# A change to a kernel

A Trainium2 kernel in raw Bass. Each change is traced through the code before it is run; then its result is given, and at the end why.

## The inputs

From the reference program:

~~~python
kernel_name = 'mk_adj_resnorm_d1_adj_r2_b0c785'
_drawn_inputs = setup_inputs
def setup_inputs(seed: int=0):
    np.random.seed(seed)
    _w = jnp.asarray
    def _rec_inputs():
        import jax
        import jax.numpy as jnp
        _gk = jax.random.key(seed)
        x = -0.0005207 + 1.001 * jax.random.normal(jax.random.fold_in(_gk, 1), (4096, 128), jnp.float32)
        _a = jax.random.bernoulli(jax.random.fold_in(_gk, 2), 0.00390625, (4096, 4096))
        _a = jnp.logical_or(_a, jnp.swapaxes(_a, -1, -2))
        _a = jnp.logical_or(_a, jnp.eye(4096, dtype=bool))
        adj = _a.astype(jnp.int32)
        return (x, adj)
    x, adj = _rec_inputs()
    def _L0_gnn_setup():
        import jax, jax.numpy as jnp
        import numpy as np
        N = 4096
        IN_CH = 128
        HID = 128
        NEG_INF = -1000000000.0
        key = jax.random.key(seed)
        ks = jax.random.split(key, 7)
        inlayer = jax.random.normal(ks[0], (N, IN_CH), dtype=jnp.float32)
        adj_mat = jax.random.randint(ks[1], (N, N), 0, 2, dtype=jnp.int32)
        s0 = (6.0 / (IN_CH + HID)) ** 0.5
        s1 = (6.0 / (HID + 1)) ** 0.5
        W = jax.random.uniform(ks[2], (HID, IN_CH), jnp.float32, -s0, s0)
        w1 = jax.random.uniform(ks[3], (1, HID), jnp.float32, -s1, s1)
        b1 = jax.random.uniform(ks[4], (1,), jnp.float32, -s1, s1)
        w2 = jax.random.uniform(ks[5], (1, HID), jnp.float32, -s1, s1)
        b2 = jax.random.uniform(ks[6], (1,), jnp.float32, -s1, s1)
        return {'inlayer': inlayer, 'adj_mat': adj_mat, 'W': W, 'w1': w1, 'b1': b1, 'w2': w2, 'b2': b2}
    _L0_gnn_all = _L0_gnn_setup()
    _L0_gnn_in = {k: v for k, v in _L0_gnn_all.items() if k in ('W', 'w1', 'b1', 'w2', 'b2')}
    del _L0_gnn_all
    return {'x': x, 'adj': adj, 'L0_gnn_W': _L0_gnn_in['W'], 'L0_gnn_w1': _L0_gnn_in['w1'], 'L0_gnn_b1': _L0_gnn_in['b1'], 'L0_gnn_w2': _L0_gnn_in['w2'], 'L0_gnn_b2': _L0_gnn_in['b2']}
def setup_inputs(seed=0):
    import zlib
    import numpy as np
    out = dict(_drawn_inputs(seed))
    spreads = {}
    factors = {}
    for name, (base, spread) in spreads.items():
        noise = np.random.default_rng([zlib.crc32(name.encode()), seed]).standard_normal(out[name].shape)
        drawn = base * np.exp(spread * noise) if base else spread * noise
        out[name] = jnp.asarray(drawn.astype(out[name].dtype))
    for name, factor in factors.items():
        out[name] = (out[name] * factor).astype(out[name].dtype)
    return out
~~~

## The kernel

This version passes the check below. Parts that the changes do not touch are left out, as marked.

~~~python
from contextlib import ExitStack
import concourse.bass as bass
from concourse import mybir
ALU = mybir.AluOpType
ACT = mybir.ActivationFunctionType
F32 = mybir.dt.float32
F16 = mybir.dt.float16
BF16 = mybir.dt.bfloat16
FP8 = mybir.dt.float8e5
I32 = mybir.dt.int32
U32 = mybir.dt.uint32
I8 = mybir.dt.int8
AX_X = mybir.AxisListType.X
P = 128
SQ = 32
NEG_SLOPE = 0.01
NEG_INF = 1.0e9
EPS = 1.0e-5
SCALE = 64.0
LOW = 2048.0
TINY = 2.0 ** -60
F2_SPAN = 13.8
F_ABS = 31.0
X_MAX = 510.0
X_MIN = 0.25
EDGE = -68.0
MINUS = 0x3C3C3C3C
PLUS = 0x80808080
def gat_kernel(nc, x, adj, W, w1, b1, w2, b2, out):
    N, D = x.shape
    NT = N // P
    QT = 4
    NQ = NT // QT
    A = P // SQ
    JA = N // A
    NK = JA // SQ
    KB = 4
    NB = NK // KB
    G = P // SQ
    DV = D + 1
    BCH = 4
    CN = NK // BCH
    NXB = NK // KB
    TB = G * JA
    adj_v = adj.rearrange("(t s g) (a c) -> t a s g c", s=SQ, g=G, a=A)
    x_cols = x.rearrange("(a b r k) d -> a r b (k d)", a=A, b=NB, r=SQ)
    x_g = x.rearrange("(t s g) d -> g s t d", s=SQ, g=G)
    out_g = out.rearrange("(q c s g) d -> q g s c d", c=QT, s=SQ, g=G)
    adj_g = adj.rearrange("(t s g) j -> t g s j", s=SQ, g=G)
    with ExitStack() as ctx:
        def sb(name, shape, dt):
            return ctx.enter_context(nc.sbuf_tensor(name, shape, dt))
        def sem(name):
            return ctx.enter_context(nc.semaphore(name))
# ... lines 55 to 60 left out
        xn = sb("xn", [P, NT, D], F32)
# ... lines 62 to 93 left out
        gst = sb("gst", [P, 4], F32)
        rng = sb("rng", [P, 4], F32)
        flag = sb("flag", [P, 1], I32)
        nF2 = sb("nF2", [P, 1], F32)
        be = sb("be", [P, NK], F32)
# ... lines 99 to 120 left out
        ps = ctx.enter_context(nc.psum_tensor("ps", [P, 8, 512], F32))
        STAT_BANK = (3, 7)
        FIRST = 2
        ORDER = (1, 0, 2, 3)
# ... lines 125 to 127 left out
        b12_made = sem("b12_made")
        b12_ready = sem("b12_ready")
        f2l_act = sem("f2l_act")
        gram_made = sem("gram_made")
        den_step = sem("den_step")
        xl_in = [sem(f"xl_in{i}") for i in range(BCH)]
        xn_in = sem("xn_in")
        nat_in = [sem(f"nat_in{i}") for i in range(QT)]
        ident_zero = sem("ident_zero")
        same_step = sem("same_step")
        consts_ready = sem("consts_ready")
        pick_ready = sem("pick_ready")
        v_made = sem("v_made")
# ... lines 141 to 148 left out
        f1_made = sem("f1_made")
# ... lines 150 to 159 left out
        gst_ready = sem("gst_ready")
        nF2_ready = sem("nF2_ready")
        rng_step = sem("rng_step")
# ... lines 163 to 177 left out
        cast_done = sem("cast_done")
# ... lines 179 to 202 left out
        flag_ready = sem("flag_ready")
# ... lines 204 to 216 left out
                       (("sp", nc.sync), ("pe", nc.tensor), ("dve", nc.vector), ("pool", nc.gpsimd))}
        def xl_chunk(h):
            return xl.rearrange("p (n d) -> p n d", n=NK)[:, h * CN:(h + 1) * CN, :]
        EARLY = 4
        AHEAD = 3
        block = ctx.enter_context(nc.Block())
        def fast(eng):
            eng.wait_ge(flag_ready, 1)
            return eng.value_load(flag[0:1, 0:1], min_val=0, max_val=1)
        def apart(eng):
            eng.sem_inc(steps_begun[eng.engine], 1)
        def load_x(eng, a, h):
            bs = slice(h * NB // BCH, (h + 1) * NB // BCH)
            eng.dma_start(xl[a * SQ:(a + 1) * SQ, :].rearrange("r (b n) -> r b n", b=NB)[:, bs],
                          x_cols[a][:, bs]).then_inc(xl_in[h], 16)
        def load_part(eng, t, c, a):
            dst = nat[a * SQ:(a + 1) * SQ, c, :].rearrange("s (g c) -> s g c", g=G)
            eng.dma_start(dst, adj_v[t, a]).then_inc(nat_in[c], 16)
        def store_last(eng, c, w, g):
            eng.dma_start(out_g[NQ - 1, g][:, c:c + w],
                          post[g * SQ:(g + 1) * SQ, 1, 0, c:c + w, 0:D]).then_inc(last_stored, 16)
        @block.sync
        def _(sp):
            def load_near(t, c):
                for a in range(A // 2):
                    load_part(sp, t, c, a)
            def load_tile(q, c):
                sp.wait_ge(cast_done, QT * q + c - QT + 1)
                apart(sp)
                load_near(QT * q + c, c)
            sp.dma_start(wsb[:, :], W).then_inc(w_in, 16)
            for h in range(BCH):
                for a in range(A // 2):
                    load_x(sp, a, h)
            for t in range(QT):
                load_near(t, t)
            for c in range(AHEAD):
                load_tile(1, c)
            go = fast(sp)
            with sp.If(go):
                def load_quad(q, first=0):
                    for c in range(first, QT):
                        load_tile(q, c)
                load_quad(1, first=AHEAD)
                load_quad(2)
                load_quad(3)
                with sp.Fori(2, NQ // 2) as turn:
                    load_quad(2 * turn)
                    load_quad(2 * turn + 1)
                sp.wait_ge(out_ready, NQ - 1)
                for g in range(G):
                    sp.dma_start(out_g[NQ - 2, g], ybt[g * SQ:(g + 1) * SQ, 0]).then_inc(last_stored, 16)
                for i, (c, w) in enumerate(((0, 2), (2, 1))):
                    sp.wait_ge(last_ready, i + 1)
                    for g in range(G):
                        store_last(sp, c, w, g)
                sp.wait_ge(tile_ready, 1)
                for g in range(G // 2):
                    store_last(sp, QT - 1, 1, g)
                sp.wait_ge(out_stored[0], 16 * G * (NQ // 2 - 1))
                sp.wait_ge(out_stored[1], 16 * G * (NQ // 2 - 1))
                sp.wait_ge(last_stored, 16 * G * 4)
            with sp.Else():
                for c in range(QT):
                    sp.wait_ge(nat_in[c], 16 * A * (2 if c < AHEAD else 1))
                sp.wait_ge(cast_done, EARLY)
                with sp.Fori(0, NQ) as q:
                    for c in range(QT):
                        for g in range(G):
                            sp.dma_start(nat[g * SQ:(g + 1) * SQ, 0, :], adj_g[QT * q + c, g]).then_inc(g_adj_in, 16)
                        sp.wait_ge(g_out_ready, QT * q + c + 1)
                        apart(sp)
                        for g in range(G):
                            sp.dma_start(out_g[q, g][:, c],
                                         ybt[g * SQ:(g + 1) * SQ, 1, 0, :]).then_inc(g_stored, 16)
                        sp.wait_ge(g_stored, 16 * G * (QT * q + c + 1))
                        apart(sp)
            sp.nop()
        @block.gpsimd
        def _(pool):
# ... lines 297 to 307 left out
            pool.affine_select(out=same[:, :], in_=same[:, :], compare_op=ALU.is_ge, fill=0.0, base=0,
                               pattern=[[-SQ, A], [0, SQ]], channel_multiplier=1).then_inc(same_step, 1)
            pool.wait_ge(same_step, 2)
            pool.affine_select(out=same[:, :], in_=same[:, :], compare_op=ALU.is_ge, fill=0.0, base=SQ - 1,
                               pattern=[[SQ, A], [0, SQ]], channel_multiplier=-1).then_inc(consts_ready, 1)
            for i, m in enumerate((1, 0)):
                pool.wait_ge(den_hi[m], 1)
                pool.tensor_scalar(dlow[:, m], btv[m][:, :, D], -LOW, None, ALU.mult).then_inc(den_step, 1)
                pool.wait_ge(den_step, i + 1)
                pool.wait_ge(cs_ready[m], 1)
                pool.tensor_tensor(btv[m][:, :, DV + D], dlow[:, m], cs[:, m, :], ALU.add).then_inc(den_ready[m], 1)
            pool.wait_ge(f1_made, 2)
            pool.wait_ge(cast_done, 2)
            for g in range(G):
                pool.dma_start(xn[g * SQ:(g + 1) * SQ, :, :], x_g[g]).then_inc(xn_in, 16)
            pool.wait_ge(f1n_ready, G)
            pool.wait_ge(gst_ready, 2)
            pool.tensor_scalar(gsum[:, :], f1n[:, :], gst[:, 0:1], None, ALU.add).then_inc(row_step, 1)
            pool.tensor_scalar(ea[:, 1, :], f1n[:, :], NEG_SLOPE, None, ALU.mult).then_inc(row_step, 1)
            pool.wait_ge(row_step, 2)
            pool.tensor_scalar(mrow[:, :], gsum[:, :], 0.0, NEG_SLOPE, ALU.min, ALU.mult).then_inc(row_step, 1)
            pool.tensor_scalar(ea[:, 0, :], gsum[:, :], 0.0, None, ALU.max).then_inc(row_step, 1)
            pool.wait_ge(row_step, 4)
            pool.tensor_tensor(mrow[:, :], mrow[:, :], ea[:, 0, :], ALU.add).then_inc(row_step, 1)
            pool.wait_ge(row_step, 5)
            pool.tensor_tensor(ea[:, 0, :], gsum[:, :], mrow[:, :], ALU.subtract)
            pool.tensor_tensor(ea[:, 1, :], ea[:, 1, :], mrow[:, :], ALU.subtract).then_inc(ea_ready, 1)
            pool.tensor_tensor(rng[:, 0:1], gst[:, 0:1], gst[:, 1:2], ALU.add).then_inc(rng_step, 1)
            pool.tensor_scalar(rng[:, 1:2], gst[:, 0:1], gst[:, 1:2], None, ALU.max).then_inc(rng_step, 1)
            pool.wait_ge(rng_step, 2)
            pool.tensor_tensor(rng[:, 1:2], rng[:, 1:2], gst[:, 2:3], ALU.add).then_inc(rng_step, 1)
            pool.tensor_scalar(rng[:, 0:1], rng[:, 0:1], F2_SPAN, None, ALU.is_le).then_inc(rng_step, 1)
            pool.tensor_scalar(rng[:, 2:3], gst[:, 3:4], (SCALE * X_MAX) ** 2, None, ALU.is_le).then_inc(rng_step, 1)
            pool.tensor_scalar(rng[:, 3:4], gst[:, 3:4], (SCALE * X_MIN) ** 2 * N, None, ALU.is_ge).then_inc(rng_step, 1)
            pool.wait_ge(rng_step, 6)
            pool.tensor_scalar(rng[:, 1:2], rng[:, 1:2], F_ABS, None, ALU.is_le).then_inc(rng_step, 1)
            pool.tensor_tensor(rng[:, 2:3], rng[:, 2:3], rng[:, 3:4], ALU.mult).then_inc(rng_step, 1)
            pool.wait_ge(rng_step, 8)
            pool.tensor_tensor(rng[:, 0:1], rng[:, 0:1], rng[:, 1:2], ALU.mult).then_inc(rng_step, 1)
            pool.wait_ge(rng_step, 9)
            pool.tensor_scalar(flag[:, :], rng[:, 0:1], rng[:, 2:3], None, ALU.mult).then_inc(flag_ready, 1)
            go = fast(pool)
            with pool.If(go):
                def rows(q, s):
                    pool.wait_ge(mv_ready, q + 1)
                    apart(pool)
                    pool.tensor_scalar(nmr[:, s], mv[:, s, :, 0], -1.0, None, ALU.mult)
                    pool.tensor_scalar(vpe[:, :], mv[:, s, :, 1], EPS, None, ALU.add).then_inc(pool_step, 1)
                    pool.wait_ge(pool_step, 2 * q + 1)
                    pool.tensor_tensor(rstd[:, s], vpe[:, :], mhalf[:, :], ALU.pow).then_inc(pool_step, 1)
                    pool.wait_ge(pool_step, 2 * q + 2)
                    pool.tensor_tensor(nmr[:, s], nmr[:, s], rstd[:, s], ALU.mult).then_inc(rstd_ready, 1)
                def store(q, s):
                    pool.wait_ge(out_ready, q + 1)
                    apart(pool)
                    for g in range(G):
                        pool.dma_start(out_g[q, g], ybt[g * SQ:(g + 1) * SQ, s]).then_inc(out_stored[s], 16)
                rows(0, 0)
                with pool.Fori(1, NQ // 2) as turn:
# ... lines 367 to 390 left out
        def _(act):
# ... lines 392 to 399 left out
            def load_far(t, c):
                for a in range(A // 2, A):
                    load_part(act, t, c, a)
            def signs(t, c, between={}):
                for g in range(G):
                    ins = act.activation(sgn[:, c, g * JA:(g + 1) * JA], f2b[:, :], ACT.Sign,
                                         bias=nf1l[:, bass.ds(G * t + g, 1)], scale=-1.0)
                    if g in between:
                        between[g]()
                ins.then_inc(sign_ready, 1)
            def xT_out(b):
                act.wait_ge(x_turned, b + 1)
                act.activation(xT[:, b * 512:(b + 1) * 512], ps[:, 4 + b % 2, :], ACT.Copy,
                               accum_out=xt8[:, b:b + 1]).then_inc(xT_ready, 1)
            def f2_copy():
                act.wait_ge(f1_made, 1)
                act.activation(f2l[:, 0:KB], ps[:, 0, FIRST * KB:FIRST * KB + KB], ACT.Copy).then_inc(f2l_act, 1)
            def f2_sums(i, n0):
                act.wait_ge(xv_ready, i + 1)
                for n in range(n0, n0 + KB):
                    at = ((i - 1) * KB + n - n0) * D
                    ins = act.activation(junk[:, at:at + D], xv[:, n * D:(n + 1) * D], ACT.Copy,
                                         accum_out=f2l[:, n:n + 1])
                ins.then_inc(f2l_act, 1)
            def scales(m, src):
                act.wait_ge(exp_ready, 2 - m)
                act.activation(cs[:, m, :], src[:, :], ACT.Copy, scale=SCALE * LOW).then_inc(cs_ready[m], 1)
                act.activation(btv[m][:, :, D], src[:, :], ACT.Copy, scale=SCALE).then_inc(den_hi[m], 1)
            def scale_act(h):
                act.wait_ge(cs_ready[0], 1)
                act.wait_ge(table_ready[1], h + 1)
                for i in range(CN):
                    ins = act.activation(ybuf[:, h, i], xl_chunk(h)[:, i], ACT.Copy,
                                         scale=cs[:, 0, h * CN + i:h * CN + i + 1])
                ins.then_inc(y_act, 1)
            def rows_out():
                act.wait_ge(nf1_made, 2)
                for g in range(G):
                    rows = slice(g * SQ, (g + 1) * SQ)
                    act.activation(f1n[rows, :], ps[rows, 6, 128:256].rearrange("p (t g) -> p t g", g=G)[:, :, g],
                                   ACT.Copy, scale=-1.0).then_inc(f1n_ready, 1)
                act.activation(nf1l[:, FIRST * KB:], ps[:, 6, 128 + FIRST * KB:256], ACT.Copy).then_inc(nf1l_ready, 1)
                act.wait_ge(xsum_made, 1)
                act.activation(xeps[:, 0:D], ps[:, 0, 0:D], ACT.Copy, scale=LOW * TINY / N).then_inc(xeps_ready, 1)
            def split_x(m, h):
                if m == 1:
                    act.wait_ge(y_ready[1], h + 1)
                elif h == 0:
                    act.wait_ge(y_act, 1)
                else:
                    act.wait_ge(y_ready[0], h)
                act.activation(btv[m][:, h * CN:(h + 1) * CN, 0:D], ybuf[:, h], ACT.Copy,
                               scale=1.0 / LOW).then_inc(hi_ready[m], 1)
# ... lines 453 to 503 left out
            with act.If(go):
                def ahead(q, c, n, loaded=False):
                    t, slot = QT * q + c + n, (c + n) % QT
                    act.wait_ge(comb_done, t - QT + 1)
                    if not loaded:
                        load_far(t, slot)
                    signs(t, slot)
                def evacuate(q, s, c):
                    act.wait_ge(sums_made, QT * q + c + 1)
                    if c == 0 and not (isinstance(q, int) and q < 2):
                        act.wait_ge(total_ready, q - 1)
                    for m in range(2):
                        ins = act.activation(post[:, s, m, c, :], ps[:, 2 * c + m, 0:2 * DV], ACT.Copy,
                                             scale=ac[:, m, bass.ds(QT * q + c, 1)])
                    ins.then_inc(sums_out, 1)
                def normalise(q, s):
                    act.wait_ge(rstd_ready, q + 1)
                    for c in range(QT):
                        ins = act.activation(ybt[:, s, c, :], ybt[:, s, c, :], ACT.Identity,
                                             bias=nmr[:, s, c:c + 1], scale=rstd[:, s, c:c + 1])
                    ins.then_inc(out_ready, 1)
                LEAD = 6
                def quad(q, s, leads=(LEAD,) * QT):
                    for c in range(QT):
                        if c < len(leads):
                            ahead(q, c, leads[c])
                        evacuate(q, s, c)
                        if c == 3 and not (isinstance(q, int) and q < 1):
                            normalise(q - 1, 1 - s)
# ... lines 533 to 548 left out
                def evacuate_minus(c):
                    t = NT - QT + c
                    act.wait_ge(minus_made, t - EARLY + 1)
                    act.activation(post[:, 1, 1, c, :], ps[:, 2 * c + 1, 0:2 * DV], ACT.Copy,
                                   scale=ac[:, 1, t:t + 1]).then_inc(sums_out, 1)
                def normalise_last(i, c, w):
                    act.wait_ge(last_scale_step, 2 * (i + 1))
                    for k in range(c, c + w):
                        rows = post[:, 1, 0, k, 0:D]
                        ins = act.activation(rows, rows, ACT.Identity, bias=nmr_l[:, k:k + 1],
                                             scale=rstd_l[:, k:k + 1])
                    ins.then_inc(last_ready, 1)
# ... lines 561 to 573 left out
                    act.wait_ge(g_max_ready, t + 1)
                    act.activation(P_nat, P_nat, ACT.Exp, bias=gnmax[:, 0:1],
                                   accum_out=gden[:, 0:1]).then_inc(g_exp_ready, 1)
            act.nop()
        @block.vector
        def _(dve):
            def f2_products(i, n0, n1, s0=None):
                w = n1 - n0
                s0 = n0 if s0 is None else s0
                dve.wait_ge(xl_in[n0 // CN], 16 * A)
                dve.tensor_tensor(xv.rearrange("p (n d) -> p n d", n=NK)[:, n0:n1, :],
                                  xl.rearrange("p (n d) -> p n d", n=NK)[:, n0:n1, :],
                                  vsb[:, None, 0:D].to_broadcast([P, w, D]), ALU.mult).then_inc(xv_ready, 1)
                dve.wait_ge(xv_ready, i + 1)
                dve.tensor_reduce(f2l[:, s0:n1], xv.rearrange("p (n d) -> p n d", n=NK)[:, s0:n1, :], AX_X,
                                  ALU.add).then_inc(f2l_ready, 1)
            def f2_rows():
                dve.transpose(f2b.rearrange("p (b r k) -> p b k r", r=SQ, k=KB),
                              f2l.rearrange("p (b k o) -> p b k o", k=KB, o=1).to_broadcast([P, NB, KB, SQ])
                              ).then_inc(f2b_ready, 1)
            def spread_f1(part, n0, n1, bank, at):
                w = n1 - n0
                dve.wait_ge(f1_made, part + 1)
                dve.scalar_tensor_tensor(out=f1s[:, :, n0:n1],
                                         in0=ps[:, bank, None, at:at + w].to_broadcast([P, A, w]),
                                         scalar=b12[:, 0:1],
                                         in1=same.rearrange("p (a s) -> p a s", a=A)[:, :, 0:1].to_broadcast([P, A, w]),
                                         op0=ALU.add, op1=ALU.mult).then_inc(f1s_ready, 1)
            def stat_max(j, c0, c1):
                w = c1 - c0
                dve.wait_ge(stat_turned, j + 1)
                dve.tensor_reduce(stmax[0:w, j:j + 1], ps[0:w, STAT_BANK[j], P:2 * P], AX_X,
                                  ALU.max).then_inc(stmax_ready, 1)
                dve.wait_ge(stmax_ready, j + 1)
                dve.tensor_scalar(stdiag[0:w, c0:c1], ident[0:w, 0:w], stmax[0:w, j:j + 1], None,
                                  ALU.mult).then_inc(diag_ready, 1)
            def stat_out(j, c0, c1):
                dve.wait_ge(gst_made, j + 1)
                dve.tensor_copy(gst[:, c0:c1], ps[:, STAT_BANK[j], 64 + c0:64 + c1]).then_inc(gst_ready, 1)
                dve.wait_ge(gst_ready, j + 1)
            def scale_x(m, h):
                part = slice(h * CN, (h + 1) * CN)
                dve.tensor_tensor(ybuf[:, h], xl_chunk(h), cs[:, m, part, None].to_broadcast([P, CN, D]),
                                  ALU.mult).then_inc(y_ready[m], 1)
            def low_x(m, h):
                part = slice(h * CN, (h + 1) * CN)
                dve.wait_ge(hi_ready[m], h + 1 if m else ORDER.index(h) + 1)
                dve.scalar_tensor_tensor(out=btv[m][:, part, DV:DV + D], in0=btv[m][:, part, 0:D], scalar=-LOW,
                                         in1=ybuf[:, h], op0=ALU.mult, op1=ALU.add).then_inc(table_ready[m], 1)
            def cast(t, c, q):
                dve.wait_ge(nat_in[c], 16 * A * (q + 1))
                dve.tensor_scalar(mn[:, c % 2], nat[:, c], 0, EDGE, ALU.is_gt, ALU.mult).then_inc(cast_done, 1)
            def combine(t, c):
                dve.wait_ge(cast_done, t + 1)
                dve.wait_ge(sign_ready, t + 1)
                dve.scalar_tensor_tensor(out=mn_w[c % 2], in0=sgn_w[c], scalar=MINUS, in1=mn_w[c % 2],
                                         op0=ALU.bitwise_xor, op1=ALU.bitwise_and).then_inc(comb_done, 1)
            def turn(t, c):
                dve.wait_ge(comb_done, t + 1)
                if not (isinstance(t, int) and t < QT):
                    dve.wait_ge(sums_made, t - QT + 1)
                dve.transpose(turned[c].rearrange("p (b g s) -> p g b s", b=NB, g=G),
                              mn_w[c % 2].rearrange("p (g b r) -> p g b r", g=G, b=NB)).then_inc(turn_done, 1)
            def plus(t, c):
                dve.wait_ge(turn_done, t + 1)
                dve.tensor_scalar(plus_w[c], turned[c], PLUS, 1, ALU.bitwise_and,
                                  ALU.logical_shift_right).then_inc(plus_ready, 1)
            dve.wait_ge(consts_ready, 1)
            dve.tensor_reduce(pick[:, :], ident.rearrange("p (a r) -> p r a", a=A), AX_X,
                              ALU.add).then_inc(pick_ready, 1)
            dve.wait_ge(pick_ready, 1)
            dve.tensor_scalar(alike.rearrange("p (c s) -> p c s", c=A), pick[:, None, :].to_broadcast([P, A, SQ]),
                              -1.0, None, ALU.mult).then_inc(alike_ready, 1)
            dve.wait_ge(w12_made, 1)
            dve.tensor_copy(w12[:, :], ps[:, 7, 256:258]).then_inc(w12_ready, 1)
            dve.wait_ge(v_made, 1)
            dve.tensor_copy(vsb[:, :], ps[:, 6, 0:D + 2]).then_inc(vsb_ready, 1)
            dve.wait_ge(vsb_ready, 1)
            f2_products(0, KB, CN)
            f2_products(1, CN, 2 * CN, CN + KB)
            f2_products(2, 2 * CN, 3 * CN, 2 * CN + KB)
            dve.wait_ge(consts_ready, 2)
            dve.wait_ge(b12_ready, 1)
            dve.wait_ge(f2l_act, 2)
            spread_f1(0, 0, FIRST * KB, 0, 0)
            f2_products(3, 3 * CN, 4 * CN)
            dve.wait_ge(f2l_ready, 4)
            dve.wait_ge(f2l_act, 3)
            f2_rows()
            dve.tensor_reduce(stat[:, 0:1], f2l[:, :], AX_X, ALU.max)
            dve.tensor_reduce(stat[:, 1:2], f2l[:, :], AX_X, ALU.min, negate=True).then_inc(stat_ready, 1)
            dve.wait_ge(cs_ready[1], 1)
            scale_x(1, 0)
            stat_max(0, 0, 2)
            scale_x(1, 1)
            stat_out(0, 0, 2)
            dve.tensor_scalar(nF2[:, :], gst[:, 0:1], -1.0, None, ALU.mult).then_inc(nF2_ready, 1)
            scale_x(1, 2)
            scale_x(1, 3)
            cast(0, 0, 0)
            combine(0, 0)
            low_x(1, 0)
            turn(0, 0)
            low_x(1, 1)
            low_x(1, 2)
            low_x(1, 3)
            spread_f1(1, FIRST * KB, NK, 7, 0)
            dve.wait_ge(xT_ready, NB)
            dve.tensor_reduce(xt1[:, :], xt8[:, :], AX_X, ALU.add).then_inc(xt1_ready, 1)
            cast(1, 1, 0)
            combine(1, 1)
            dve.wait_ge(f1n_ready, G)
            dve.tensor_reduce(stat[:, 2:3], f1n[:, :], AX_X, ALU.max, apply_absolute_value=True)
            dve.wait_ge(gram_made, 1)
            dve.tensor_reduce(stat[:, 3:4], ps[:, 4, 0:D], AX_X, ALU.max).then_inc(stat_ready, 1)
            turn(1, 1)
            dve.wait_ge(cs_ready[0], 1)
# ... lines 691 to 713 left out
            with dve.If(go):
                def pair(u, q, h):
                    for t, c in [(2 * u + i, 2 * h + i) for i in range(2)]:
                        cast(t, c, q)
                        combine(t, c)
                        turn(t, c)
                        plus(t, c)
                def moments(q, s):
                    if isinstance(q, int) and q == 0:
                        dve.wait_ge(xn_in, 16 * G)
                        dve.wait_ge(xeps_ready, 1)
                    dve.wait_ge(sums_out, QT * (q + 1))
                    dve.tensor_tensor(post[:, s, 0], post[:, s, 0], post[:, s, 1], ALU.add).then_inc(sums_added, 1)
                    dve.wait_ge(sums_added, q + 1)
                    dve.tensor_tensor(post[:, s, 1, :, 0:DV], post[:, s, 0, :, DV:2 * DV],
                                      xeps[:, None, :].to_broadcast([P, QT, DV]), ALU.add).then_inc(low_lifted, 1)
                    dve.wait_ge(low_lifted, q + 1)
                    dve.scalar_tensor_tensor(out=ntot[:, :, :], in0=post[:, s, 1, :, 0:DV], scalar=1.0 / LOW,
                                             in1=post[:, s, 0, :, 0:DV], op0=ALU.mult,
                                             op1=ALU.add).then_inc(total_ready, 1)
                    dve.wait_ge(total_ready, q + 1)
                    dve.reciprocal(rec[:, :], ntot[:, :, D]).then_inc(rec_ready, 1)
                    dve.wait_ge(rec_ready, q + 1)
                    if not (isinstance(q, int) and q < 2):
                        dve.wait_ge(out_stored[s], 8 * G * (q - s))
                    apart(dve)
                    for c in range(QT):
                        dve.scalar_tensor_tensor(out=ybt[:, s, c, :], in0=ntot[:, c, 0:D], scalar=rec[:, c:c + 1],
                                                 in1=xn[:, bass.ds(QT * q + c, 1), :].rearrange("p o d -> p (o d)"),
                                                 op0=ALU.mult, op1=ALU.add).then_inc(y_done, 1)
                    dve.wait_ge(y_done, QT * (q + 1))
                    for c in range(QT):
                        dve.bn_stats(bns[:, s, c, :], ybt[:, s, c, :]).then_inc(bn_step, 1)
                    dve.wait_ge(bn_step, QT * (q + 1))
                    apart(dve)
                    for c in range(QT):
                        ins = dve.bn_aggr(mv[:, s, c, :], bns[:, s, c, :])
                    ins.then_inc(mv_ready, 1)
                def quad(q, s):
                    pair(2 * q, q, 0)
                    moments(q - 2, s)
                    pair(2 * q + 1, q, 1)
# ... lines 756 to 764 left out
                def step(ins):
                    nonlocal steps
                    steps += 1
                    ins.then_inc(last_step, 1)
                def finish(c, w):
# ... lines 770 to 786 left out
                    dve.tensor_scalar(vpe_l[:, c:c + w], mv[:, s, c:c + w, 1], EPS, None,
                                      ALU.add).then_inc(last_var_ready, 1)
                def low_part(c, w):
                    return post[:, s, 1, c:c + w, 0:DV] if c == 0 else post[:, s, 0, c:c + w, DV:2 * DV]
                def lift(c):
                    dve.wait_ge(sums_out, QT * q + c + 1)
                    low = post[:, s, 1, c, DV:2 * DV]
                    step(dve.tensor_tensor(low, low, xeps[:, :], ALU.add))
                def join(c):
                    t = QT * q + c
                    dve.wait_ge(sums_made, t + 1)
                    dve.wait_ge(last_step, steps)
                    step(dve.scalar_tensor_tensor(out=post[:, s, 0, c], in0=ps[:, 2 * c, 0:2 * DV],
                                                  scalar=ac[:, 0, t:t + 1], in1=post[:, s, 1, c], op0=ALU.mult,
                                                  op1=ALU.add))
                    dve.wait_ge(last_step, steps)
                moments(NQ - 2, 0)
                dve.wait_ge(rstd_ready, NQ - 2)
                dve.wait_ge(sums_out, QT * q + 2)
                step(dve.tensor_tensor(post[:, s, 0, 0:2], post[:, s, 0, 0:2], post[:, s, 1, 0:2], ALU.add))
                dve.wait_ge(last_step, steps)
                step(dve.tensor_tensor(post[:, s, 1, 0:2, 0:DV], post[:, s, 0, 0:2, DV:2 * DV],
                                       xeps[:, None, :].to_broadcast([P, 2, DV]), ALU.add))
                dve.wait_ge(last_step, steps)
# ... lines 811 to 819 left out
                dve.tensor_scalar(rows, rows, mv[:, s, QT - 1, 0:1], rstd_l[:, QT - 1:QT], ALU.subtract,
                                  ALU.mult).then_inc(tile_ready, 1)
            with dve.Else():
                f2r = bt[:, 0].bitcast(F32)[:, 0:N]
# ... lines 824 to 827 left out
                dve.wait_ge(sums_made, EARLY)
                for j in range(2 * A):
                    dve.wait_ge(g_f2_made, j + 1)
                    dve.tensor_copy(f2r[:, j * 512:(j + 1) * 512].rearrange("p (t g s) -> p t g s", g=G, s=SQ),
                                    ps[:, j % 2, :].rearrange("p (t s g) -> p t g s", g=G, s=SQ)).then_inc(g_f2_ready, 1)
                dve.wait_ge(g_f2_ready, 2 * A)
                dve.wait_ge(xn_in, 16 * G)
                STEPS = 7
                with dve.Fori(0, NT) as t:
                    dve.tensor_scalar(z, f2r, f1n[:, bass.ds(t, 1)], None, ALU.add).then_inc(g_step, 1)
                    dve.wait_ge(g_step, STEPS * t + 1)
                    dve.scalar_tensor_tensor(out=z, in0=z, scalar=NEG_SLOPE, in1=z, op0=ALU.mult,
                                             op1=ALU.max).then_inc(g_step, 1)
                    dve.wait_ge(g_adj_in, 16 * G * (t + 1))
                    dve.tensor_scalar(s_nat.rearrange("p (t g s) -> p t g s", g=G, s=SQ),
# ... lines 843 to 845 left out
                    dve.scalar_tensor_tensor(out=s_nat, in0=s_nat, scalar=NEG_INF, in1=z, op0=ALU.mult,
                                             op1=ALU.add).then_inc(g_step, 1)
                    dve.wait_ge(g_step, STEPS * t + 4)
                    dve.tensor_reduce(gnmax[:, 0:1], s_nat, AX_X, ALU.max, negate=True).then_inc(g_max_ready, 1)
                    for j in range(NXB):
                        dve.wait_ge(g_turned, NXB * t + j + 1)
# ... lines 852 to 855 left out
                    dve.scalar_tensor_tensor(out=ybt[:, 0, 0, :], in0=ps[:, 2, 0:D], scalar=rec[:, 0:1],
                                             in1=xn[:, bass.ds(t, 1), :].rearrange("p o d -> p (o d)"),
                                             op0=ALU.mult, op1=ALU.add).then_inc(g_step, 1)
                    dve.wait_ge(g_step, STEPS * t + 6)
                    dve.bn_stats(bns[:, 0, 0, :], ybt[:, 0, 0, :]).then_inc(g_step, 1)
# ... lines 861 to 869 left out
        def _(pe):
            def turn_stats(j, c0, c1):
                pe.wait_ge(stat_ready, j + 1)
                pe.transpose(ps[0:c1 - c0, STAT_BANK[j], P:2 * P], stat[:, c0:c1],
                             ident[:, :]).then_inc(stat_turned, 1)
            def widen_stats(j, c0, c1):
                pe.wait_ge(diag_ready, j + 1)
                pe.matmul(ps[:, STAT_BANK[j], 64 + c0:64 + c1], ones[0:c1 - c0, :], stdiag[0:c1 - c0, c0:c1],
                          start=True, stop=True).then_inc(gst_made, 1)
            def turn_x(b):
                pe.wait_ge(xl_in[b // 2], 16 * A)
                if b >= 2:
                    pe.wait_ge(xT_ready, b - 1)
                for k in range(KB):
                    n = b * KB + k
                    ins = pe.transpose(ps[:, 4 + b % 2, k * P:(k + 1) * P], xl[:, n * D:(n + 1) * D], ident[:, :])
                ins.then_inc(x_turned, 1)
            def f1_columns(b):
                pe.wait_ge(xT_ready, b + 1)
                bank, n0 = (0, 0) if b < FIRST else (7, FIRST * KB)
                for k in range(KB):
                    n = b * KB + k
                    if b == 0:
                        to, v = ps[:, 0, n:n + FIRST * KB + 1:FIRST * KB], vsb[:, D:D + 2]
                    else:
                        to, v = ps[:, bank, n - n0:n - n0 + 1], vsb[:, D:D + 1]
                    ins = pe.matmul(to, xT[:, n * P:(n + 1) * P], v, start=True, stop=True)
                if b in (FIRST - 1, NB - 1):
                    ins.then_inc(f1_made, 1)
# ... lines 899 to 931 left out
            def edge_sums(c, m, n0=0, n1=NK, first=0, last=NK):
                for n in range(n0, n1):
                    ins = pe.matmul(ps[:, 2 * c + m, 0:2 * DV], mask_f[c][m][:, n // KB, n % KB, :], btv[m][:, n, :],
                                    start=(n == first), stop=(n == last - 1))
                return ins
            def minus_sums(t, h):
                pe.wait_ge(table_ready[1], h + 1)
                return edge_sums(t, 1, h * CN, (h + 1) * CN)
            def gram(h):
                pe.wait_ge(hi_ready[1], h + 1)
                for n in range(h * CN, (h + 1) * CN):
                    ins = pe.matmul(ps[:, 4, 0:D], btv[1][:, n, 0:D], btv[1][:, n, 0:D], start=(n == 0),
                                    stop=(n == NK - 1))
                return ins
            def plus_sums(h, tiles):
                pe.wait_ge(table_ready[0], ORDER.index(h) + 1)
                for t in tiles:
                    pe.wait_ge(plus_ready, t + 1)
                    ins = edge_sums(t, 0, h * CN, (h + 1) * CN, ORDER[0] * CN, (ORDER[-1] + 1) * CN)
                    if h == ORDER[-1]:
                        ins.then_inc(sums_made, 1)
            pe.wait_ge(turn_done, 1)
            pe.wait_ge(den_ready[1], 1)
            minus_sums(0, 0)
            minus_sums(0, 1)
            gram(0)
            gram(1)
            pe.wait_ge(f1s_ready, 2)
            pe.wait_ge(nf1l_ready, 1)
            pe.matmul(ps[:, 6, 128:256], alike[:, :], f1s.rearrange("p a n -> p (a n)"), start=True,
                      stop=True).then_inc(nf1_made, 1)
            pe.wait_ge(xt1_ready, 1)
            pe.matmul(ps[:, 0, 0:D], xt1[:, 0:1].to_broadcast([P, P]), ident[:, :], start=True,
                      stop=True).then_inc(xsum_made, 1)
            minus_sums(0, 2)
            gram(2)
            gram(3).then_inc(gram_made, 1)
            minus_sums(0, 3)
            turn_stats(1, 2, 4)
            pe.wait_ge(gst_ready, 1)
            pe.wait_ge(turn_done, 2)
            edge_sums(1, 1, 0, NK // 2)
            widen_stats(1, 2, 4)
            edge_sums(1, 1, NK // 2, NK)
# ... lines 976 to 985 left out
            plus_sums(ORDER[3], range(3))
            pe.wait_ge(gst_ready, 2)
            pe.wait_ge(nf1l_ready, 2)
            pe.wait_ge(turn_done, 4)
# ... lines 990 to 994 left out
                def tile(t, c):
                    pe.wait_ge(sums_out, t - QT + 1)
                    pe.wait_ge(turn_done, t + 1)
                    apart(pe)
                    edge_sums(c, 1).then_inc(minus_made, 1)
                    pe.wait_ge(plus_ready, t + 1)
                    apart(pe)
                    edge_sums(c, 0).then_inc(sums_made, 1)
# ... lines 1003 to 1005 left out
            with pe.Else():
# ... lines 1007 to 1009 left out
                    a, half = j // 2, j % 2
                    if j >= 2:
                        pe.wait_ge(g_f2_ready, j - 1)
                    pe.matmul(ps[:, j % 2, :], ident[:, a * SQ:a * SQ + 1].to_broadcast([P, P]),
                              f2b[:, half * 512:(half + 1) * 512], start=True, stop=True).then_inc(g_f2_made, 1)
                pe.wait_ge(g_f2_ready, 2 * A)
                pe.wait_ge(xn_in, 16 * G)
                with pe.Fori(0, NT) as t:
                    pe.wait_ge(g_exp_ready, t + 1)
                    for j in range(NXB):
                        if j >= 2:
                            pe.wait_ge(g_pt_ready, NXB * t + j - 1)
                        for k in range(KB):
# ... lines 1023 to 1031 left out
_INS = ["x", "adj", "L0_gnn_W", "L0_gnn_w1", "L0_gnn_b1", "L0_gnn_w2", "L0_gnn_b2"]
def kernel(**inputs):
# ... lines 1034 to 1038 left out
    for name in _INS:
        a = np.ascontiguousarray(inputs[name])
        arrays[f"in_{name}"] = a
        args.append(nc.dram_tensor(f"in_{name}", a.shape, mybir.dt.from_np(a.dtype), kind="ExternalInput").ap())
    out = nc.dram_tensor("out", inputs["x"].shape, F32, kind="ExternalOutput").ap()
# ... lines 1044 to 1047 left out
~~~

## The check

Each version is built for the chip and then run in the instruction-level simulator with its race detector on. The run must end, and the outputs must be finite and agree with the reference within bounds. A version can fail by a data race, a semaphore race, a deadlock, NaN or inf, wrong values, a read of memory that it has not written, or a refusal by the build. The simulator fills memory that was never written with NaN and refuses most reads of bytes that still belong to an earlier tile.

## Change 1, to the kernel above

~~~diff
--- before.py
+++ after.py
@@ -244,6 +244,10 @@
                 sp.wait_ge(cast_done, QT * q + c - QT + 1)
                 apart(sp)
                 load_near(QT * q + c, c)
+            def load_rows(q):
+                for g in range(G):
+                    sp.dma_start(xn[g * SQ:(g + 1) * SQ, QT * q:QT * (q + 1), :],
+                                 x_g[g][:, QT * q:QT * (q + 1)]).then_inc(xn_in, 16)
             sp.dma_start(wsb[:, :], W).then_inc(w_in, 16)
             for h in range(BCH):
                 for a in range(A // 2):
@@ -257,12 +261,13 @@
                 def load_quad(q, first=0):
                     for c in range(first, QT):
                         load_tile(q, c)
+                sp.wait_ge(f1_made, 2)
                 load_quad(1, first=AHEAD)
-                load_quad(2)
-                load_quad(3)
-                with sp.Fori(2, NQ // 2) as turn:
-                    load_quad(2 * turn)
-                    load_quad(2 * turn + 1)
+                load_rows(0)
+                for q in range(2, NQ):
+                    load_quad(q)
+                    load_rows(q - 1)
+                load_rows(NQ - 1)
                 sp.wait_ge(out_ready, NQ - 1)
                 for g in range(G):
                     sp.dma_start(out_g[NQ - 2, g], ybt[g * SQ:(g + 1) * SQ, 0]).then_inc(last_stored, 16)
@@ -277,6 +282,9 @@
                 sp.wait_ge(out_stored[1], 16 * G * (NQ // 2 - 1))
                 sp.wait_ge(last_stored, 16 * G * 4)
             with sp.Else():
+                sp.wait_ge(f1_made, 2)
+                for q in range(NQ):
+                    load_rows(q)
                 for c in range(QT):
                     sp.wait_ge(nat_in[c], 16 * A * (2 if c < AHEAD else 1))
                 sp.wait_ge(cast_done, EARLY)
@@ -316,12 +324,12 @@
                 pool.wait_ge(den_step, i + 1)
                 pool.wait_ge(cs_ready[m], 1)
                 pool.tensor_tensor(btv[m][:, :, DV + D], dlow[:, m], cs[:, m, :], ALU.add).then_inc(den_ready[m], 1)
-            pool.wait_ge(f1_made, 2)
-            pool.wait_ge(cast_done, 2)
-            for g in range(G):
-                pool.dma_start(xn[g * SQ:(g + 1) * SQ, :, :], x_g[g]).then_inc(xn_in, 16)
+            pool.wait_ge(gst_ready, 1)
+            pool.tensor_tensor(rng[:, 0:1], gst[:, 0:1], gst[:, 1:2], ALU.add).then_inc(rng_step, 1)
+            pool.tensor_scalar(rng[:, 1:2], gst[:, 0:1], gst[:, 1:2], None, ALU.max).then_inc(rng_step, 1)
+            pool.wait_ge(rng_step, 2)
+            pool.tensor_scalar(rng[:, 0:1], rng[:, 0:1], F2_SPAN, None, ALU.is_le).then_inc(rng_step, 1)
             pool.wait_ge(f1n_ready, G)
-            pool.wait_ge(gst_ready, 2)
             pool.tensor_scalar(gsum[:, :], f1n[:, :], gst[:, 0:1], None, ALU.add).then_inc(row_step, 1)
             pool.tensor_scalar(ea[:, 1, :], f1n[:, :], NEG_SLOPE, None, ALU.mult).then_inc(row_step, 1)
             pool.wait_ge(row_step, 2)
@@ -332,20 +340,15 @@
             pool.wait_ge(row_step, 5)
             pool.tensor_tensor(ea[:, 0, :], gsum[:, :], mrow[:, :], ALU.subtract)
             pool.tensor_tensor(ea[:, 1, :], ea[:, 1, :], mrow[:, :], ALU.subtract).then_inc(ea_ready, 1)
-            pool.tensor_tensor(rng[:, 0:1], gst[:, 0:1], gst[:, 1:2], ALU.add).then_inc(rng_step, 1)
-            pool.tensor_scalar(rng[:, 1:2], gst[:, 0:1], gst[:, 1:2], None, ALU.max).then_inc(rng_step, 1)
-            pool.wait_ge(rng_step, 2)
-            pool.tensor_tensor(rng[:, 1:2], rng[:, 1:2], gst[:, 2:3], ALU.add).then_inc(rng_step, 1)
-            pool.tensor_scalar(rng[:, 0:1], rng[:, 0:1], F2_SPAN, None, ALU.is_le).then_inc(rng_step, 1)
-            pool.tensor_scalar(rng[:, 2:3], gst[:, 3:4], (SCALE * X_MAX) ** 2, None, ALU.is_le).then_inc(rng_step, 1)
-            pool.tensor_scalar(rng[:, 3:4], gst[:, 3:4], (SCALE * X_MIN) ** 2 * N, None, ALU.is_ge).then_inc(rng_step, 1)
+            pool.wait_ge(gst_ready, 2)
+            pool.tensor_scalar(rng[:, 2:3], gst[:, 2:3], rng[:, 1:2], F_ABS, ALU.add, ALU.is_le).then_inc(rng_step, 1)
+            pool.tensor_scalar(rng[:, 3:4], gst[:, 3:4], (SCALE * X_MAX) ** 2, rng[:, 0:1], ALU.is_le,
+                               ALU.mult).then_inc(rng_step, 1)
+            pool.wait_ge(rng_step, 5)
+            pool.tensor_scalar(rng[:, 1:2], gst[:, 3:4], (SCALE * X_MIN) ** 2 * N, rng[:, 2:3], ALU.is_ge,
+                               ALU.mult).then_inc(rng_step, 1)
             pool.wait_ge(rng_step, 6)
-            pool.tensor_scalar(rng[:, 1:2], rng[:, 1:2], F_ABS, None, ALU.is_le).then_inc(rng_step, 1)
-            pool.tensor_tensor(rng[:, 2:3], rng[:, 2:3], rng[:, 3:4], ALU.mult).then_inc(rng_step, 1)
-            pool.wait_ge(rng_step, 8)
-            pool.tensor_tensor(rng[:, 0:1], rng[:, 0:1], rng[:, 1:2], ALU.mult).then_inc(rng_step, 1)
-            pool.wait_ge(rng_step, 9)
-            pool.tensor_scalar(flag[:, :], rng[:, 0:1], rng[:, 2:3], None, ALU.mult).then_inc(flag_ready, 1)
+            pool.tensor_scalar(flag[:, :], rng[:, 1:2], rng[:, 3:4], None, ALU.mult).then_inc(flag_ready, 1)
             go = fast(pool)
             with pool.If(go):
                 def rows(q, s):
@@ -577,13 +580,15 @@
             act.nop()
         @block.vector
         def _(dve):
-            def f2_products(i, n0, n1, s0=None):
+            def f2_products(i, n0, n1, s0=None, between=None):
                 w = n1 - n0
                 s0 = n0 if s0 is None else s0
                 dve.wait_ge(xl_in[n0 // CN], 16 * A)
                 dve.tensor_tensor(xv.rearrange("p (n d) -> p n d", n=NK)[:, n0:n1, :],
                                   xl.rearrange("p (n d) -> p n d", n=NK)[:, n0:n1, :],
                                   vsb[:, None, 0:D].to_broadcast([P, w, D]), ALU.mult).then_inc(xv_ready, 1)
+                if between:
+                    between()
                 dve.wait_ge(xv_ready, i + 1)
                 dve.tensor_reduce(f2l[:, s0:n1], xv.rearrange("p (n d) -> p n d", n=NK)[:, s0:n1, :], AX_X,
                                   ALU.add).then_inc(f2l_ready, 1)
@@ -654,9 +659,10 @@
             f2_products(2, 2 * CN, 3 * CN, 2 * CN + KB)
             dve.wait_ge(consts_ready, 2)
             dve.wait_ge(b12_ready, 1)
-            dve.wait_ge(f2l_act, 2)
-            spread_f1(0, 0, FIRST * KB, 0, 0)
-            f2_products(3, 3 * CN, 4 * CN)
+            def first_f1():
+                dve.wait_ge(f2l_act, 2)
+                spread_f1(0, 0, FIRST * KB, 0, 0)
+            f2_products(3, 3 * CN, 4 * CN, between=first_f1)
             dve.wait_ge(f2l_ready, 4)
             dve.wait_ge(f2l_act, 3)
             f2_rows()
@@ -666,20 +672,20 @@
             scale_x(1, 0)
             stat_max(0, 0, 2)
             scale_x(1, 1)
+            scale_x(1, 2)
+            scale_x(1, 3)
             stat_out(0, 0, 2)
             dve.tensor_scalar(nF2[:, :], gst[:, 0:1], -1.0, None, ALU.mult).then_inc(nF2_ready, 1)
-            scale_x(1, 2)
-            scale_x(1, 3)
             cast(0, 0, 0)
             combine(0, 0)
             low_x(1, 0)
             turn(0, 0)
             low_x(1, 1)
-            low_x(1, 2)
-            low_x(1, 3)
             spread_f1(1, FIRST * KB, NK, 7, 0)
             dve.wait_ge(xT_ready, NB)
             dve.tensor_reduce(xt1[:, :], xt8[:, :], AX_X, ALU.add).then_inc(xt1_ready, 1)
+            low_x(1, 2)
+            low_x(1, 3)
             cast(1, 1, 0)
             combine(1, 1)
             dve.wait_ge(f1n_ready, G)
@@ -720,8 +726,8 @@
                         plus(t, c)
                 def moments(q, s):
                     if isinstance(q, int) and q == 0:
-                        dve.wait_ge(xn_in, 16 * G)
                         dve.wait_ge(xeps_ready, 1)
+                    dve.wait_ge(xn_in, 16 * G * (q + 1))
                     dve.wait_ge(sums_out, QT * (q + 1))
                     dve.tensor_tensor(post[:, s, 0], post[:, s, 0], post[:, s, 1], ALU.add).then_inc(sums_added, 1)
                     dve.wait_ge(sums_added, q + 1)
@@ -801,6 +807,7 @@
                                                   op1=ALU.add))
                     dve.wait_ge(last_step, steps)
                 moments(NQ - 2, 0)
+                dve.wait_ge(xn_in, 16 * G * NQ)
                 dve.wait_ge(rstd_ready, NQ - 2)
                 dve.wait_ge(sums_out, QT * q + 2)
                 step(dve.tensor_tensor(post[:, s, 0, 0:2], post[:, s, 0, 0:2], post[:, s, 1, 0:2], ALU.add))
@@ -831,7 +838,7 @@
                     dve.tensor_copy(f2r[:, j * 512:(j + 1) * 512].rearrange("p (t g s) -> p t g s", g=G, s=SQ),
                                     ps[:, j % 2, :].rearrange("p (t s g) -> p t g s", g=G, s=SQ)).then_inc(g_f2_ready, 1)
                 dve.wait_ge(g_f2_ready, 2 * A)
-                dve.wait_ge(xn_in, 16 * G)
+                dve.wait_ge(xn_in, 16 * G * NQ)
                 STEPS = 7
                 with dve.Fori(0, NT) as t:
                     dve.tensor_scalar(z, f2r, f1n[:, bass.ds(t, 1)], None, ALU.add).then_inc(g_step, 1)
@@ -953,9 +960,6 @@
             pe.wait_ge(turn_done, 1)
             pe.wait_ge(den_ready[1], 1)
             minus_sums(0, 0)
-            minus_sums(0, 1)
-            gram(0)
-            gram(1)
             pe.wait_ge(f1s_ready, 2)
             pe.wait_ge(nf1l_ready, 1)
             pe.matmul(ps[:, 6, 128:256], alike[:, :], f1s.rearrange("p a n -> p (a n)"), start=True,
@@ -963,9 +967,12 @@
             pe.wait_ge(xt1_ready, 1)
             pe.matmul(ps[:, 0, 0:D], xt1[:, 0:1].to_broadcast([P, P]), ident[:, :], start=True,
                       stop=True).then_inc(xsum_made, 1)
-            minus_sums(0, 2)
+            minus_sums(0, 1)
+            gram(0)
+            gram(1)
             gram(2)
             gram(3).then_inc(gram_made, 1)
+            minus_sums(0, 2)
             minus_sums(0, 3)
             turn_stats(1, 2, 4)
             pe.wait_ge(gst_ready, 1)
@@ -1013,7 +1020,7 @@
                     pe.matmul(ps[:, j % 2, :], ident[:, a * SQ:a * SQ + 1].to_broadcast([P, P]),
                               f2b[:, half * 512:(half + 1) * 512], start=True, stop=True).then_inc(g_f2_made, 1)
                 pe.wait_ge(g_f2_ready, 2 * A)
-                pe.wait_ge(xn_in, 16 * G)
+                pe.wait_ge(xn_in, 16 * G * NQ)
                 with pe.Fori(0, NT) as t:
                     pe.wait_ge(g_exp_ready, t + 1)
                     for j in range(NXB):
~~~

### Trace

1. The hunks, in order.
   - sync: `load_rows(q)` is added, four DMAs into `xn[:, 4q:4q+4, :]`, each `.then_inc(xn_in, 16)`.
   - sync, go branch: a wait `f1_made` 2 is added, the `Fori` becomes a Python loop, and `load_rows` calls sit between `load_quad` calls.
   - sync, Else: a wait `f1_made` 2, then `load_rows(0..7)`.
   - gpsimd: the four whole-`xn` DMAs and the waits `f1_made` 2 and `cast_done` 2 go. Two `rng` maxima/sums move up behind `gst_ready` 1, and the `flag` chain is shortened to six `rng_step` increments.
   - vector: `f2_products` gains `between`; `spread_f1(0)` moves into it; `stat_out(0)` and `nF2` move behind `scale_x(1,3)`; `low_x(1,2)` and `low_x(1,3)` move behind `xt1`.
   - vector, `moments` and the last quad: `xn_in` waits become 64(q+1) and 512. Else becomes 512.
   - tensor: `minus_sums(0,1)`, `gram(0)` and `gram(1)` move behind the xsum matmul; `minus_sums(0,2)` moves behind the grams. Its Else wait becomes 512.

2. `load_rows` slices. `x_g[g][:, 4q:4q+4]` is [32, 4, 128] and `xn[32g:32g+32, 4q:4q+4, :]` is the same shape. Eight quads cover 32 tiles, and the total is 8·4·16 = 512 = 16·G·NQ. Shapes and totals agree.

3. What held `xn` before the load? The removed gpsimd waits were `f1_made` 2 and `cast_done` 2. On sync, `load_tile(1,2)` waits `cast_done` 4+2-4+1 = 3 before the branch, in both branches, and `f1_made` 2 is stated in both. The old guards are therefore kept by the new issuer.

4. gpsimd `rng` chain. Steps 1 and 2 write columns 0 and 1, and wait 2 follows. Step 3 rewrites column 0. Step 4 reads column 1 and writes column 2; step 5 reads column 0 and writes column 3. Is step 3 finished before step 5 reads it? There is no explicit `rng_step` 3 wait, but `row_step` 5 is waited on in between, and the instruction that posts it comes later on the same engine. By the Trainium skill's TensorE page each Q7 is strict FIFO, and by its GPSIMD reference an instruction completes only when all eight cores are done, so step 3 is done by then. Wait 5 covers columns 2 and 3, step 6 writes column 1, and wait 6 precedes `flag`. The product is span·F_ABS·X_MAX·X_MIN, as before. One pointer plus one immediate per instruction is a legal scalar pair.

5. gpsimd reads of `gst` after `gst_ready` 1 touch columns 0 and 1, which `stat_out(0, 0, 2)` wrote. Columns 2 and 3 are read after `gst_ready` 2. That is covered.

6. vector, `between`: the multiply posts `xv_ready` 4, then `first_f1` waits `f2l_act` 2 and `f1_made` 1, then the reduce. Act's `f2_sums(i, ...)` waits on `xv_ready` i+1, already given for i up to 3. No cycle appears in the printed lines; the act sequence itself is left out.

7. vector, `stat_out(0)` later: it waits `gst_made` 1, which needs `diag_ready` 1, given by the earlier `stat_max`. Bank 3 is then read later than before. The next printed PE writer of bank 3 is `edge_sums(1, 1, ...)`, behind `pe.wait_ge(gst_ready, 1)`. The bank is free by then.

8. tensor order against vector order. PE: `minus_sums(0,0)` needs `table_ready[1]` 1, given by `low_x(1,0)`. Then `f1s_ready` 2 and `xt1_ready` are needed; vector now gives both after `low_x(1,1)` and before `low_x(1,2)`. `minus_sums(0,1)` needs 2, already given. The grams need `hi_ready[1]` up to 4, from act's `split_x`, which needs `y_ready[1]` 4; all four `scale_x` are issued without waits on PE's later work. `minus_sums(0,2)` and `(0,3)` need 3 and 4, which vector gives before its `f1n_ready` wait. That wait needs `nf1_made` 2 and then act; the PE matmul is earlier. No printed cycle.

9. PSUM groups: `minus_sums(0, ...)` accumulates in bank 1, gram in bank 4, xsum in bank 0, nf1 in bank 6. Interleaving them clears no open group's bits, because each `start` falls in its own bank.

10. Now `xn_in`. `moments(q)` waits `dve.wait_ge(xn_in, 16 * G * (q + 1))`. Question: can increments of `load_rows(q+1)` arrive before that wait is passed? First trip: `load_rows(0)` is issued after `load_tile(1,3)`, whose wait is `cast_done` 4. Then `load_quad(2)` waits `cast_done` 5, 6, 7, 8, and `load_rows(1)` follows. Vector reaches `moments(0)` in `quad(2)`, after `pair(4, 2, 0)`, which casts tiles 8 and 9. So `load_rows(1)` needs only the cast of tile 7, which precedes the wait for 64. Nothing on sync waits for `xn_in` at all.

11. Does anything else finish `load_rows(0)` before `load_rows(1)` starts? The casts of tiles 4 to 7 wait for `nat_in` from loads issued before `load_rows(0)`, and for act's far half. They say nothing of `xn`. So eight DMAs may be in flight on one semaphore.

12. Middle trip, q = 3: `load_rows(4)` follows `load_quad(5)`, whose last wait is `cast_done` 20. `moments(3)` runs in `quad(5)` after casts of tiles 20 and 21. Again the two groups may be in flight together. Last trip: `load_rows(6)` and `load_rows(NQ - 1)` are issued back to back, with no wait between them. `moments(6)` waits 448, which 384 plus any 64 of the 128 outstanding increments satisfies.

13. Might issue order on the sync queue close this? The Trainium skill's DMA page says completion is not FIFO per issuing engine, that the sixteen engines finish independently, and that two in-flight DMAs sharing one semaphore let such a cumulative wait pass early. It asks for one semaphore per in-flight slot. Each engine's own ring is consumed in order, but a fast engine may post for `load_rows(7)` before a slow one posts for `load_rows(6)`. The wait for 448 is not closed.

14. Contrast inside the kernel: `nat_in[c]` is reloaded only after a cast that itself waited on it, and the old `xn_in` had a single wait for its full total. The new intermediate waits lack that link. The consequence is an unordered read of `xn` in the `ybt` instruction, so a data race stands behind the semaphore race.

15. The 512 waits (last quad, and both Else users) are for the full total, which only all 32 DMAs can give; these are sound. `finish` is left out partly, and its `xn` read is behind the 512 wait.

16. Weighing: the value chain, PSUM order and dependency order hold in the printed lines. The fault is `xn_in` at 448 while the next group may already be incrementing. In simulated timing the rows probably land early, so values would likely be right. The forecast is a semaphore race report on `xn_in`, ahead of the data race on `xn` that it would imply. The remaining doubt is whether the detector credits order to one queue.

Verdict before the run: it fails with a semaphore race (chance of passing: 24 in 100).

### Result

The version failed with a semaphore race.

~~~text
SemaphoreRace: DVE (I-2066) waits for semaphore $112 xn_in >= 448, which can be met by SP (I-218) (incremented it to 400), SP (I-219) (incremented it to 416), SP (I-220) (incremented it to 432), SP (I-221) (incremented it to 448) and also by SP (I-222) (incremented it to 464), SP (I-223) (incremented it to 480), SP (I-224) (incremented it to 496), SP (I-225) (incremented it to 512): on hardware the wait may pass after either.
~~~

## Trying a fix

Step 12 found it: DVE I-2066 is the wait of `moments(6)` for 448, SP I-218 to I-221 are `load_rows(6)`, I-222 to I-225 `load_rows(7)`. Each group must start only after all earlier ones have landed; one wait in `load_rows` covers every printed call.

~~~diff
--- before.py
+++ after.py
@@ -246,4 +246,6 @@
                 load_near(QT * q + c, c)
             def load_rows(q):
+                if q:
+                    sp.wait_ge(xn_in, 16 * G * q)
                 for g in range(G):
                     sp.dma_start(xn[g * SQ:(g + 1) * SQ, QT * q:QT * (q + 1), :],
~~~

With the full count of 64q reached before group q is issued, its increments are ordered after all that `moments(q - 1)` counts, so 448 can come only from groups 0 to 6. The sync wait depends only on DMAs already issued, which adds no cycle, and the total stays 512. The remaining risk is a second fault hidden so far, for instance in the reordered `rng` chain or in left-out lines; the closed order outweighs it. Chance of passing: 86 in 100.

The patched version passed the check.

The pass confirms that the wait in `load_rows` closes the race and that no second fault stood behind it in the check; the version was not run on a chip. It is a cure that gives up the overlap between row groups. The sentence that each group must start only after the earlier ones have landed asks more than the rule does: increments ordered after the wait that does not count them are safe too. In Else only the total of 512 is waited for, so the wait adds needless order there; placing it before the go branch's calls alone would also do.

## Why change 1 failed

Settled rule: an increment outside a wait's count is safe when ordered after that wait or after the increments it counted. The Trainium skill's DMA page adds that completion is not FIFO per issuing engine. Before the change, `xn_in` had four increments and every wait asked for their full total, 64. Change 1 added waits for part of the total and issues `load_rows(7)` right behind `load_rows(6)`, so the increments of group 7 are ordered neither after the wait for 448 nor after the increments that it counts. By that page a chip would be exposed too with change 1: DVE could read `xn` rows before they land (not run).

The trace in hindsight. The forecast was right, and steps 12 and 13 decided it. Step 14 miscounts when it gives the old `xn_in` a single wait: the printed code had three, one in `moments` and two in the Else branches, each for the full total, so its contrast stands.

The result settles the doubt of step 16: the detector does not credit one queue with order for this pair. The message does not name the waits for 64 and 256 of steps 10 to 12; the patched version orders those groups as well. The placement of `moments` in the first and last quads rests partly on left-out lines, as does act's order in step 6.

The data race on `xn` in step 14 was not reported. In the patched version each group starts only after the earlier ones have landed, which leaves it no opening.

To carry over. When one whole load is split into groups that count up one DMA semaphore, check for each intermediate wait that the next group's issue is ordered after that wait, or after the landing of the groups it counts. Issue order on one queue does not supply this; look especially at the last two groups, which here are issued back to back.
